# A change to a kernel

A Trainium2 kernel in raw Bass. Each change is traced through the code before it is run; then its result is given, and at the end why.

## The inputs

From the reference program:

~~~python
kernel_name = 'mk_macaron_d1_jaxref_r8_efb70e'
_drawn_inputs = setup_inputs
def setup_inputs(seed: int=0):
    np.random.seed(seed)
    _w = jnp.asarray
    def _L0_attn_setup():
        import jax, jax.numpy as jnp
        import numpy as np
        B, S, D_IN, D_OUT = (4, 256, 128, 128)
        key = jax.random.key(seed)
        k1, k2, k3, k4 = jax.random.split(key, 4)
        scale = 1.0 / np.sqrt(D_IN)
        return {'x': jax.random.normal(k1, (B, S, D_IN), dtype=jnp.float32), 'W_q': jax.random.normal(k2, (D_IN, D_OUT), dtype=jnp.float32) * scale, 'W_k': jax.random.normal(k3, (D_IN, D_OUT), dtype=jnp.float32) * scale, 'W_v': jax.random.normal(k4, (D_IN, D_OUT), dtype=jnp.float32) * scale}
    _L0_attn_in = _L0_attn_setup()
    def _L0_ffn_setup():
        import jax, jax.numpy as jnp
        import numpy as np
        BLOCK = 16
        _GRID = jnp.array([0.0, 0.5, 1.0, 1.5, 2.0, 3.0, 4.0, 6.0], dtype=jnp.float32)
        _MID = jnp.array([0.25, 0.75, 1.25, 1.75, 2.5, 3.5, 5.0], dtype=jnp.float32)
        def fp4_quant_dequant(x):
            shape = x.shape
            xb = x.reshape(shape[:-1] + (shape[-1] // BLOCK, BLOCK))
            scale = jnp.max(jnp.abs(xb), axis=-1, keepdims=True) / 6.0
            scale = jnp.maximum(scale, jnp.float32(1e-12))
            xn = xb / scale
            idx = jnp.searchsorted(_MID, jnp.abs(xn))
            q = _GRID[idx] * jnp.sign(xn) * scale
            return q.reshape(shape)
        def fp4_linear(x, w):
            xq = fp4_quant_dequant(x)
            wq = fp4_quant_dequant(w)
            return jnp.einsum('bsk,nk->bsn', xq, wq)
        key = jax.random.key(seed)
        k1, k2, k3, k4 = jax.random.split(key, 4)
        H, I = (128, 352)
        x = jax.random.normal(k1, (4, 512, H), dtype=jnp.float32)
        w_gate = jax.random.normal(k2, (I, H), dtype=jnp.float32) * 0.02
        w_up = jax.random.normal(k3, (I, H), dtype=jnp.float32) * 0.02
        w_down = jax.random.normal(k4, (H, I), dtype=jnp.float32) * 0.02
        return {'x': x, 'w_gate': w_gate, 'w_up': w_up, 'w_down': w_down}
    _L0_ffn_in = _L0_ffn_setup()
    _d = {'L0_attn_x': _L0_attn_in['x'], 'L0_attn_W_q': _L0_attn_in['W_q'], 'L0_attn_W_k': _L0_attn_in['W_k'], 'L0_attn_W_v': _L0_attn_in['W_v'], 'L0_ffn_w_gate': _L0_ffn_in['w_gate'], 'L0_ffn_w_up': _L0_ffn_in['w_up'], 'L0_ffn_w_down': _L0_ffn_in['w_down']}
    _x0 = _d['L0_attn_x']
    _d['L0_attn_x'] = jax.random.normal(jax.random.fold_in(jax.random.key(seed), 1), (8, 512, 128), dtype=_x0.dtype)
    del _x0
    return _d
def setup_inputs(seed=0):
    import zlib
    import numpy as np
    out = dict(_drawn_inputs(seed))
    spreads = {}
    factors = {'L0_ffn_w_gate': 5.753, 'L0_ffn_w_up': 5.591, 'L0_ffn_w_down': 5.614}
    for name, (base, spread) in spreads.items():
        noise = np.random.default_rng([zlib.crc32(name.encode()), seed]).standard_normal(out[name].shape)
        drawn = base * np.exp(spread * noise) if base else spread * noise
        out[name] = jnp.asarray(drawn.astype(out[name].dtype))
    for name, factor in factors.items():
        out[name] = (out[name] * factor).astype(out[name].dtype)
    return out
~~~

## The kernel

This version passes the check below. Parts that the changes do not touch are left out, as marked.

~~~python
from contextlib import ExitStack
import concourse.bass as bass
from concourse import mybir
F32 = mybir.dt.float32
BF16 = mybir.dt.bfloat16
ALU = mybir.AluOpType
ACT = mybir.ActivationFunctionType
AX = mybir.AxisListType
P = 128
BLOCK = 16
EPS = 1e-5
LEAST_SCALE = 1e-12
ROUND_SQUARE = 0.19 * 2.0 ** 22
ROUND_BASE = 1.125 * 2.0 ** 22
TIE_DOWN = 1.0 + 2.0 ** -21
def macaron_kernel(nc, x, W_q, W_k, W_v, w_gate, w_up, w_down, out):
    B, SEQ, D = x.shape
    F = w_gate.shape[0]
    T = SEQ // P
    NB = D // BLOCK
    FB = F // BLOCK
    FC = -(-F // P)
    FLAST = F - (FC - 1) * P
    WR = 88
# ... lines 25 to 30 stand in the diff
    with ExitStack() as ctx:
        def sb(name, shape, dt=F32):
            return ctx.enter_context(nc.sbuf_tensor(name, shape, dt))
        def bank(name):
            return ctx.enter_context(nc.psum_tensor(name, [P, 512], F32))
        def sem(name):
            return ctx.enter_context(nc.semaphore(name))
        resid = sb("resid", [P, B * T, D])
        ident = sb("ident", [P, P])
# ... lines 40 to 46 left out
        w_raw = [sb("w_gate_raw", [P, WC * D]), sb("w_up_raw", [P, WC * D]), sb("w_down_raw", [P, F])]
        w_amax = sb("w_amax", [P, 3, WC * NB])
        w_nscale = sb("w_nscale", [P, 3, WC * NB])
# ... lines 50 to 56 stand in the diff
        wdT = sb("wdT", [P, FC, D])
        qkv_raw = sb("qkv_raw", [P, 3, P])
        qkT = sb("qkT", [P, 2, P])
        w_qk = sb("w_qk", [P, P])
        w_value = qkv_raw[:, 2, :]
# ... lines 62 to 97 left out
        b_g = ctx.enter_context(nc.psum_tensor("b_g", [P, 2, 512], F32))
        b_u = ctx.enter_context(nc.psum_tensor("b_u", [P, 2, 512], F32))
        b_s = ctx.enter_context(nc.psum_tensor("b_s", [P, 2, 512], F32))
        b_d = bank("b_d")
        s_x0 = sem("x0_loaded")
# ... lines 103 to 112 stand in the diff
        s_wsq = sem("w_sq_ready")
        s_wq4 = sem("w_q4_ready")
        s_wT = sem("w_transposed")
        s_wcopy = sem("w_copied")
# ... lines 117 to 119 left out
        s_qkc = sem("w_qk_copied")
# ... lines 121 to 123 left out
        s_xinv = sem("x_inv_ready")
# ... lines 125 to 127 left out
        s_xsum = sem("x_sum_done")
# ... lines 129 to 165 left out
        s_hq_dve = sem("last_hq_by_vector")
# ... lines 167 to 172 stand in the diff
                self.mean_var = sb(f"{name}_mean_var", [P, T, 2])
# ... lines 174 to 187 left out
        def steps(step, first, last):
            for k in range(first, last + 1):
                step(k, k)
        def loop(eng, step, first, last, unroll):
            with eng.Fori(first, last + 2 - unroll, unroll) as i:
                for u in range(unroll):
# ... lines 194 to 265 stand in the diff
            attend(B - 1, B - 1, (0,))
# ... lines 267 to 270 left out
            weights("table for feed-forward")
# ... lines 272 to 278 stand in the diff
        def pair(k):
# ... lines 280 to 282 left out
        def rows_to_scale(base, b, k, new_rows):
# ... lines 284 to 287 left out
        def rows_to_normalise(base, b, k, new_rows):
            if base == 0:
                return (b + 2, k % 2) if new_rows and seq(k + 2) else None
            m = AHEAD + k // 2
            return (m, m % 2) if k >= 0 and k % 2 == 0 and m < B else None
# ... lines 293 to 308 stand in the diff
            sp.wait_ge(s_before_last, 1)
            sp.dma_start(out_v[:, (B - 2) * T:(B - 1) * T, :], tiles(B - 2)).then_inc(s_out, 16)
            sp.wait_ge(s_ffn, 2 * B - 2)
            sp.dma_start(out_v[:, (B - 3) * T:(B - 2) * T, :], tiles(B - 3)).then_inc(s_out, 16)
            for part, (t, n) in enumerate(((0, 2), (2, 1), (3, 1))):
                at = (B - 1) * T + t
                sp.wait_ge(s_last, part + 1)
                sp.dma_start(out_v[:, at:at + n, :], resid[:, at:at + n, :]).then_inc(s_out, 16)
            sp.wait_ge(s_out, 16 * (B + 2))
# ... lines 318 to 325 stand in the diff
            g.memset(eps[:, :], EPS).then_inc(s_const, 1)
            g.memset(ident[:, :], 0.0).then_inc(s_const, 1)
            g.memset(ident_b[:, :], 0.0).then_inc(s_const, 1)
            g.memset(causal[:, :], 0.0).then_inc(s_const, 1)
            g.memset(hq[:, :, :, F:], 0.0).then_inc(s_const, 1)
            pool.wait_ge(s_const, 8)
            for m in (ident, ident_b):
                g.affine_select(out=m[:, :], in_=m[:, :], compare_op=ALU.not_equal, fill=1.0, base=0,
                                pattern=[[-1, P]], channel_multiplier=1).then_inc(s_const, 1)
# ... lines 335 to 352 stand in the diff
                    w_quotient(m)
                elif piece == "rescale":
                    w_rescale(m)
# ... lines 356 to 382 left out
            def x_add_magic(n):
                pool.wait_ge(s_xmagic, n + 1)
                pool.wait_ge(s_xgrid, n)
                g.tensor_tensor(x_sum[:, :], x_magic[:, :], x_v4[:, :], ALU.add).then_inc(s_xsum, 1)
# ... lines 387 to 406 left out
            def h_rescale(n, j, start, some=(0, 1)):
# ... lines 408 to 411 left out
                for t in some:
                    g.tensor_tensor(hq[:, j, t, 0:F].rearrange("p (n k) -> p n k", k=BLOCK),
                                    h_ngrid[:, j, t * F:(t + 1) * F].rearrange("p (n k) -> p n k", k=BLOCK),
                                    h_nscale[:, j, t * FB:(t + 1) * FB].unsqueeze(2)
                                    .to_broadcast([P, FB, BLOCK]), ALU.mult).then_inc(s_hq, 1)
            def add_down(b):
                pool.wait_ge(s_dout, b + 1)
# ... lines 419 to 425 stand in the diff
                    if 0 in parts:
                        if not start and k == B + 1:
                            h_rescale(2 * g - 3, 1, False, (0,))
                            add_down(b - 4)
                        elif pair(2 * k - 3):
                            h_rescale(2 * g - 3, 1, start and k == 2)
                        if x1:
                            pool.wait_ge(s_xsum, base + x1[0])
                            x_quotient(base + x1[0], x1[1])
                        if not start and k == B:
                            last_h_quotient(2 * g - 1)
                        elif pair(2 * k - 1):
                            h_quotient(2 * g - 1, 1)
                    if 1 in parts:
                        if x1 and not start:
                            x_add_magic(base + x1[0])
                        if x2:
                            inv_std(ffn_norm, base + x2[0], False)
                        if pair(2 * k - 2):
                            h_rescale(2 * g - 2, 0, start and k == 1)
                    if 2 in parts:
                        if x1:
                            if start:
                                pool.wait_ge(s_xT, x1[0] - 1)
                            x_rescale(base + x1[0], xq[:, x1[1], :, :] if start
                                      else late_xq[:, bass.ds(x1[0] * T, T), :])
                        if pair(2 * k):
                            h_quotient(2 * g, 0)
                        if seq(k - 2) and not start and k < B - 1:
                            add_down(b - 2)
                return step
            def att_step(b, k, parts=range(T)):
# ... lines 458 to 467 left out
                if ahead(k - 3) and 3 in parts:
                    pool.wait_ge(s_xsum, B + b - 3)
                    x_quotient(B + b - 3, (k - 3) % 2)
                if ahead(k - 4) and 3 in parts:
                    x_rescale(B + b - 4, late_xq[:, bass.ds((b - 4) * T, T), :])
            def rows(base):
# ... lines 474 to 485 stand in the diff
                        x_rescale(m, xq[:, m % 2, :, :])
                return part
            run_layers(pool, ffn(0), rows(0), att_step, ffn(B), rows(B), weights)
        @block.scalar
        def _(act):
# ... lines 491 to 510 stand in the diff
                for t in some:
                    last = s.activation(xn[:, par, t, :], resid[:, bass.ds(b * T + t, 1), :], ACT.Identity,
                                        bias=ffn_norm.nmean_rstd[:, t:t + 1], scale=ffn_norm.rstd[:, t:t + 1])
                if some[-1] == T - 1:
                    last.then_inc(ffn_norm.s_rows, 1)
            def x_scales(n):
                act.wait_ge(s_xb, 2 * n + 2)
                act.wait_ge(s_xq, n)
                s.activation(x_nscale[:, :].rearrange("p (a c) -> p a c", c=3), x_down_scale[:, :, 0:3], ACT.Copy,
                             scale=-1.0 / TIE_DOWN).then_inc(s_xscale, 1)
            def h_scales(n, j, start):
                act.wait_ge(s_hmath, 2 * n + 2)
                if not start:
                    act.wait_ge(s_hq, 2 * n - 2)
                s.activation(h_nscale[:, j, :], h_down_scale[:, j, :], ACT.Copy, scale=-1.0 / TIE_DOWN).then_inc(s_hns, 1)
            def x_square(n):
                act.wait_ge(s_xv, n + 1)
                s.activation(x_sq[:, :], x_v4[:, :], ACT.Square, scale=ROUND_SQUARE ** 0.5).then_inc(s_xsq, 1)
            def x_square_in_bank(n):
                act.wait_ge(s_xv, n + 1)
                act.wait_ge(s_xqT, n)
                act.wait_ge(s_xgrid, n)
                s.activation(b_x[:, :], x_v4[:, :], ACT.Square, scale=ROUND_SQUARE ** 0.5).then_inc(s_xmagic, 1)
            def x_round_number(n, squares):
                act.wait_ge(s_xsq, squares)
                act.wait_ge(s_xgrid, n)
                s.activation(x_magic[:, :], x_sq[:, :], ACT.Identity, bias=round_base[:, :]).then_inc(s_xmagic, 1)
            def x_copy(n, par, start):
# ... lines 539 to 541 left out
                s.activation(xqT[:, par, :], b_x[:, :], ACT.Copy).then_inc(s_xqT, 1)
            def silu(n, j, start):
# ... lines 544 to 546 left out
                s.activation(sg[:, j, :, :], b_g[:, :, 0:F], ACT.Silu).then_inc(s_silu, 1)
# ... lines 548 to 554 stand in the diff
                    act.wait_ge(s_hgrid, n)
                s.activation(b_s[:, :, 0:F], h_v4[:, j, :].rearrange("p (t f) -> p t f", t=2), ACT.Square,
                             scale=ROUND_SQUARE ** 0.5).then_inc(s_hsq, 1)
            def last_h_square(n):
                for t in range(2):
                    act.wait_ge(s_hv, n + 1 + t)
                    s.activation(b_u[:, t, 0:F], h_v4[:, 1, t * F:(t + 1) * F], ACT.Square,
                                 scale=ROUND_SQUARE ** 0.5).then_inc(s_hsq, 1)
            def h_copy(n, start):
                for t in range(2):
# ... lines 565 to 567 left out
                    s.activation(hqT[:, t, :], b_g[:, t, 0:FC * P], ACT.Copy).then_inc(s_hqT, 1)
            def ffn_finish(n, b, signal):
                act.wait_ge(s_down, 4 * n + 4)
                s.activation(tiles(b), b_d[:, :].rearrange("p (t d) -> p t d", t=T), ACT.Copy).then_inc(signal, 1)
            def down_copy(n):
                act.wait_ge(s_down, 4 * n + 4)
# ... lines 574 to 580 stand in the diff
                    if 0 in parts:
                        if pair(2 * k - 1):
                            h_scales(2 * g - 1, 1, start and k == 1)
                        if x1:
                            x_scales(base + x1[0])
                        if seq(k):
                            silu(2 * g, 0, start and k == 0)
                        if x1:
                            if start:
                                x_square_in_bank(x1[0])
                            else:
# ... lines 592 to 598 stand in the diff
                            last_h_square(2 * g - 1)
                        elif pair(2 * k - 1):
                            h_square(2 * g - 1, 1, "rounded")
                        if seq(k):
                            silu(2 * g + 1, 1, start and k == 0)
# ... lines 604 to 611 stand in the diff
                            ffn_finish(g - 2, b - 2, s_before_last)
                        elif pair(2 * k - 3) and k < B:
# ... lines 614 to 620 stand in the diff
                            h_square(2 * g, 0, "rounded" if k > 0 else "weights" if start else "scores")
                return step
            def weights(piece, m=0):
                if piece == "table for feed-forward":
                    act.wait_ge(s_table, 1)
                    load_table(ACT.Silu)
                elif piece == "square":
# ... lines 628 to 638 stand in the diff
                act.wait_ge(s_pT, n + 1)
                if not first:
                    act.wait_ge(s_o, n - 1)
                w = (i + 1) * P
                s.activation(probsT[:, i % 2, 0:w], b_u[:, i % 2, 0:w], ACT.Copy).then_inc(s_pTc_act, 1)
            def att_step(b, k, parts=range(T)):
                for i in parts:
# ... lines 646 to 655 left out
                    if seq(k + 1):
                        nxt = (k + 1) % 2
                        if i == 0:
# ... lines 659 to 662 left out
                            s.activation(anT[:, nxt, :], b_x[:, :], ACT.Copy).then_inc(s_anTc, 1)
                        if i == 1:
                            act.wait_ge(s_aq, b + 2)
                            s.activation(aqT[:, nxt, :], b_x[:, :], ACT.Copy).then_inc(s_aqT, 1)
                        if i == 3:
# ... lines 668 to 670 left out
                            s.activation(av[:, nxt, :, :], b_x[:, :].rearrange("p (t d) -> p t d", t=T),
                                         ACT.Copy).then_inc(s_av, 1)
                    if i in (2, 3) and seq(k):
                        probs_copy(n - 1, i - 1, k == 0 and i == 2)
# ... lines 675 to 681 stand in the diff
                    if i == 2 and ahead(k - 2):
                        x_normalise(B + b - 2, b - 2, k % 2, (2, 3))
            def rows(base):
                def part(m, stage):
                    if stage == "transpose":
                        x_copy(base + m, m % 2, base + m < 2)
                    elif base > 0:
                        return
                    elif stage == "normalise":
# ... lines 691 to 700 stand in the diff
        def _(dve):
            v = nc.vector
            v.memset(x_amax[:, T * NB:T * NB + 1], 1.0).then_inc(s_xpad, 1)
            def blocks(ap):
# ... lines 705 to 730 stand in the diff
                    dve.wait_ge(norm.s_rstd, 2 * n)
                for t in range(T):
                    last = v.bn_stats(norm.stats[:, t, :], resid[:, bass.ds(b * T + t, 1), :])
                last.then_inc(norm.s_stats, 1)
            def mean_variance(norm):
                for t in range(T):
                    last = v.bn_aggr(norm.mean_var[:, t, :], norm.stats[:, t, :])
                last.then_inc(norm.s_mean_var, 1)
# ... lines 739 to 742 left out
            def x_down(n):
                dve.wait_ge(s_xb, 2 * n + 1)
                dve.wait_ge(s_xscale, n)
                v.tensor_scalar(x_down_scale[:, :, 0:3], x_amax[:, :].rearrange("p (a c) -> p a c", c=3),
                                TIE_DOWN / 6.0, LEAST_SCALE, ALU.mult, ALU.max).then_inc(s_xb, 1)
# ... lines 748 to 773 left out
            def x_take_magic(n):
                dve.wait_ge(s_xsum, n + 1)
                dve.wait_ge(s_xq, n)
                v.tensor_tensor(x_ngrid[:, :], x_magic[:, :], x_sum[:, :], ALU.subtract).then_inc(s_xgrid, 1)
            def x_add_square(n):
                dve.wait_ge(s_xmagic, n + 1)
                dve.wait_ge(s_xgrid, n)
                v.scalar_tensor_tensor(x_sum[:, :], b_x[:, :], ROUND_BASE, x_v4[:, :],
                                       ALU.add, ALU.add).then_inc(s_xsum, 1)
            def x_take_square(n):
                dve.wait_ge(s_xsum, n + 1)
                dve.wait_ge(s_xq, n)
                v.scalar_tensor_tensor(x_ngrid[:, :], b_x[:, :], ROUND_BASE, x_sum[:, :],
                                       ALU.add, ALU.subtract).then_inc(s_xgrid, 1)
# ... lines 788 to 814 left out
            def finish_last():
                for done, bank, t, n in ((8 * B - 2, b_d[:, 0:2 * P], 0, 2), (8 * B - 1, b_x[:, 0:P], 2, 1),
                                         (8 * B, b_s[:, 0, 0:P], 3, 1)):
                    at = (B - 1) * T + t
                    dve.wait_ge(s_down, done)
# ... lines 820 to 826 stand in the diff
                    if 0 in parts:
                        if pair(2 * k - 1):
                            hidden(2 * g - 1, 1)
                        if x1:
# ... lines 831 to 855 left out
                    if 2 in parts:
# ... lines 857 to 874 left out
                        if seq(k) and (start or k < B - 1):
# ... lines 876 to 883 stand in the diff
                dve.wait_ge(s_pT, n + 1)
                if not first:
                    dve.wait_ge(s_o, n - 1)
                w = (i + 1) * P
                v.tensor_copy(probsT[:, i % 2, 0:w], b_u[:, i % 2, 0:w]).then_inc(s_pTc_dve, 1)
            def add_mixed(b, par):
# ... lines 890 to 895 left out
                last.then_inc(s_att, 1)
# ... lines 897 to 941 left out
            def rows(base):
                def part(m, stage):
# ... lines 944 to 950 left out
                    elif stage == "scales":
# ... lines 952 to 954 left out
# ... lines 955 to 961 stand in the diff
        def _(pe):
            t_ = nc.tensor
            pe.wait_ge(s_const, 11)
            def w_transpose(m):
# ... lines 966 to 983 stand in the diff
                elif piece == "qk product":
                    pe.wait_ge(s_qkTc, 1)
                    t_.matmul(b_d[:, 0:P], qkT[:, 0, :], qkT[:, 1, :], start=True, stop=True).then_inc(s_qk, 1)
# ... lines 987 to 990 left out
            def x_transpose(n, rows, start):
# ... lines 992 to 994 left out
                for t in range(T):
                    last = t_.transpose(b_x[:, t * P:(t + 1) * P], rows(t), ident[:, :])
                last.then_inc(s_xT, 1)
            def gate(n, j, g, par, bank):
# ... lines 999 to 1005 stand in the diff
                    if bank == "copied":
                        pe.wait_ge(s_hqT, 2 * n - 7 + t)
                    elif bank == "attention":
                        pe.wait_ge(s_att, B - 1 + t)
                    c = 2 * j + t
# ... lines 1011 to 1025 stand in the diff
                    if last_pair and t == 1:
# ... lines 1027 to 1031 left out
                    for c in range(FC):
                        last = t_.transpose(b_g[:, t, c * P:(c + 1) * P], hq[:, j, t, c * P:(c + 1) * P], ident[:, :])
                    last.then_inc(s_hT, 1)
            def down(n, j, g, b, k, start):
# ... lines 1036 to 1042 stand in the diff
                        pe.wait_ge(s_before_last, 1)
                    elif j == 0 and t == 0:
# ... lines 1045 to 1053 left out
                    for c in range(FC):
                        r = P if c < FC - 1 else FLAST
                        last = t_.matmul(at, hqT[0:r, t, c * P:(c + 1) * P], wdT[0:r, c, :],
                                         start=not start and not before_last and c == 0,
# ... lines 1058 to 1064 stand in the diff
                    if 0 in parts:
                        if seq(k):
                            gate(2 * g, 0, g, k % 2, first_bank if k == 0 else "silu" if k == 1 else "copied")
                    if 1 in parts:
                        if seq(k):
                            up(2 * g, 0, k % 2, start and k == 0)
                        if pair(2 * k - 3):
                            h_transpose(2 * g - 3, 1, False, seq(k), not start and k == B + 1)
                        if seq(k):
                            gate(2 * g + 1, 1, g, k % 2, "silu" if k < 2 else "copied")
                        if not start and k == B - 1:
                            up(2 * g + 1, 1, k % 2, False)
                        if pair(2 * k - 3):
                            down(2 * g - 3, 1, g - 2, b - 2, k - 2, start)
                        if seq(k) and (start or k < B - 1):
# ... lines 1080 to 1086 stand in the diff
                            down(2 * g - 2, 0, g - 1, b - 1, k - 1, start)
                return step
            def scores(n, i, par, b, first):
# ... lines 1090 to 1119 left out
            def att_step(b, k, parts=range(T)):
                nxt = (k + 1) % 2
                for i in parts:
# ... lines 1123 to 1142 left out
                    if seq(k + 1):
                        if i == 0:
# ... lines 1145 to 1147 left out
                            for t in range(T):
                                last = t_.transpose(b_x[:, t * P:(t + 1) * P], an[:, t, :], ident[:, :])
                            last.then_inc(s_anT, 1)
                        if i == 1:
                            pe.wait_ge(s_anTc, b + 2)
# ... lines 1153 to 1158 stand in the diff
                            last.then_inc(s_avp, 1)
# ... lines 1160 to 1166 stand in the diff
                last_ffn(b, k, new_rows, parts)
            def rows(base):
                def part(m, stage):
                    if stage == "transpose":
# ... lines 1171 to 1192 left out
~~~

## The check

Each version is built for the chip and then run in the instruction-level simulator with its race detector on. The run must end, and the outputs must be finite and agree with the reference within bounds. A version can fail by a data race, a semaphore race, a deadlock, NaN or inf, wrong values, a read of memory that it has not written, or a refusal by the build. The simulator fills memory that was never written with NaN and refuses most reads of bytes that still belong to an earlier tile. The race detector takes semaphore waits and drains, with what follows from them, as order. Queue order serves between TensorE's matmuls and transposes, except in the row-tile case below; on another engine it does not order a compute instruction's write after an earlier compute instruction's read, whatever the distance. It also counts as data races, when nothing orders them, two engines on one PSUM bank and 32-partition quadrant, reads included; two matmuls from different row tiles of one tiling mode into one bank and quadrant; and two Pool instructions in which different Q7 cores both read or both write the same 16 partitions, the cores being counted from each operand's start partition. A wait on an engine's compute instruction covers its earlier compute instructions. Most reads of SBUF or PSUM bytes last written under another tensor's name are refused, padding included.

## Change 1, to the kernel above

~~~diff
--- before.py
+++ after.py
@@ -25,6 +25,7 @@
     WC = F // WR
     PAIRS = 2
     AHEAD = 5
+    AWAKE = 10
     assert D == P and T == 4 and WR * WC == F and T * NB + 1 == 33 and 2 * FB == 44
     x_v = x.rearrange("b (t p) d -> p (b t) d", p=P)
     out_v = out.rearrange("b (t p) d -> p (b t) d", p=P)
@@ -50,7 +51,6 @@
         w_down_scale = sb("w_down_scale", [P, 3, WC * NB])
         w_inv = sb("w_inv", [P, 3, WC * NB])
         w_v4 = sb("w_v4", [P, 3, 512])
-        w_sq = sb("w_sq", [P, 3, 512], BF16)
         w_sum = sb("w_sum", [P, 3, 512])
         w_q4 = sb("w_q4", [P, 3, 512])
         wguT = sb("wguT", [P, 2, F])
@@ -103,10 +103,10 @@
         s_x1 = sem("x1_loaded")
         s_x2 = sem("x_rest_loaded")
         s_w = [sem("w_gate_loaded"), sem("w_up_loaded"), sem("w_down_loaded")]
-        s_wqkv = sem("wqkv_loaded")
+        s_wqkv = sem("w_q_and_w_k_loaded")
+        s_wvalue = sem("w_v_loaded")
         s_const = sem("constants_made")
         s_table = sem("tables_loaded")
-        s_wzero = sem("w_raw_zeroed")
         s_wmath = sem("w_math")
         s_wround = sem("w_round_math")
         s_wv = sem("w_v4_ready")
@@ -167,6 +167,10 @@
         s_before_last = sem("sequence_before_last_finished")
         s_last = sem("last_sequence_parts_finished")
         s_out = sem("stored")
+        def w_sq(m):
+            return b_u[:, m, :] if m < 2 else b_d
+        def w_rows(m):
+            return WR if m < 2 else P
         class LayerNorm:
             def __init__(self, name):
                 self.stats = sb(f"{name}_stats", [P, T, 6])
@@ -194,72 +198,72 @@
                     step(i + u, first + u)
         def run_layers(eng, first, first_rows, attend, last, last_rows, weights):
             first_rows(0, "statistics")
-            weights("quantise", 0)
+            weights("largest", 0)
+            weights("inverse", 0)
             first_rows(0, "normalise")
             weights("quotient", 0)
-            first_rows(1, "statistics")
+            weights("largest", 1)
             first_rows(0, "scales")
             weights("square", 0)
-            weights("quantise", 1)
+            weights("inverse", 1)
             weights("round", 0)
+            weights("qk turn")
+            weights("keep awake")
             weights("quotient", 1)
-            first_rows(0, "rounding")
+            first_rows(0, "square")
             weights("rescale", 0)
             weights("square", 1)
             first_rows(0, "grid")
+            weights("qk copy")
             weights("turn", 0)
-            first_rows(1, "normalise")
             weights("copy", 0)
             weights("round", 1)
+            weights("qk product")
             first_rows(0, "transpose")
-            weights("quantise", 2)
             weights("rescale", 1)
-            weights("quotient", 2)
+            weights("qk product copy")
+            first_rows(1, "statistics")
             weights("turn", 1)
             weights("copy", 1)
-            first_rows(1, "scales")
+            first(0, 0, False, (0,))
+            weights("largest", 2)
+            weights("inverse", 2)
+            first_rows(1, "normalise")
+            weights("quotient", 2)
             first_rows(2, "statistics")
             weights("square", 2)
+            first(0, 0, False, (1,))
+            first_rows(2, "normalise")
+            first_rows(1, "scales")
+            first(0, 0, False, (2,))
+            first_rows(1, "square")
+            first_rows(1, "grid")
             weights("round", 2)
-            first_rows(1, "rounding")
-            first_rows(2, "normalise")
-            first_rows(1, "grid")
-            first(0, 0, False, (0,))
             weights("rescale", 2)
-            first_rows(2, "scales")
-            first(0, 0, False, (1,))
+            first(0, 0, False, (3,))
             weights("turn", 2)
             weights("copy", 2)
-            first(0, 0, False, (2,))
-            first_rows(3, "statistics")
-            weights("qk")
-            first_rows(2, "rounding")
-            weights("qk product")
-            first(1, 1, False, (0,))
-            first_rows(3, "normalise")
-            first(1, 1, False, (1,))
-            first_rows(2, "grid")
-            first(1, 1, False, (2,))
+            first(1, 1)
             loop(eng, first, 2, B - 3, 2)
             first(B - 2, B - 2, True, (0,))
             attend(-2, -2, (0, 1, 2))
-            first(B - 2, B - 2, True, (1, 2))
+            first(B - 2, B - 2, True, (1, 2, 3))
             attend(-2, -2, (3,))
             attend(-1, -1, (0,))
             first(B - 1, B - 1, True, (0,))
             attend(-1, -1, (1,))
             first(B - 1, B - 1, True, (1,))
             attend(-1, -1, (2,))
-            first(B - 1, B - 1, True, (2,))
+            first(B - 1, B - 1, True, (2, 3))
             first(B, B, True, (0, 1))
             attend(-1, -1, (3,))
-            first(B, B, True, (2,))
+            first(B, B, True, (2, 3))
             first(B + 1, B + 1, True, (0,))
             attend(0, 0, (0,))
             first(B + 1, B + 1, True, (1,))
             attend(0, 0, (1, 2, 3))
             attend(1, 1, (0, 1, 2))
-            first(B + 1, B + 1, True, (2,))
+            first(B + 1, B + 1, True, (2, 3))
             attend(1, 1, (3,))
             steps(attend, 2, B - 3)
             attend(B - 2, B - 2, (0, 1, 2, 3))
@@ -272,7 +276,7 @@
             attend(B, B, (0, 1, 2))
             last(0, 0, False, (0,))
             attend(B, B, (3,))
-            last(0, 0, False, (1, 2))
+            last(0, 0, False, (1, 2, 3))
             steps(last, 1, B + 1)
         def seq(k):
             return 0 <= k < B
@@ -293,16 +297,10 @@
         @block.sync
         def _(sp):
             sp.dma_start(resid[:, 0:T, :], x_v[:, 0:T, :]).then_inc(s_x0, 16)
-            sp.wait_ge(s_wzero, 2)
-            sp.dma_start(w_raw[0][0:WR, :].rearrange("p (c k) -> p c k", c=WC),
-                         w_gate.rearrange("(c p) k -> p c k", p=WR)).then_inc(s_w[0], 16)
             sp.dma_start(w_raw[1][0:WR, :].rearrange("p (c k) -> p c k", c=WC),
                          w_up.rearrange("(c p) k -> p c k", p=WR)).then_inc(s_w[1], 16)
             sp.dma_start(resid[:, T:2 * T, :], x_v[:, T:2 * T, :]).then_inc(s_x1, 16)
-            sp.dma_start(w_raw[2][:, :], w_down).then_inc(s_w[2], 16)
             sp.dma_start(resid[:, 2 * T:, :], x_v[:, 2 * T:, :]).then_inc(s_x2, 16)
-            for n, w in enumerate((W_q, W_k, W_v)):
-                sp.dma_start(qkv_raw[:, n, :], w).then_inc(s_wqkv, 16)
             with sp.Fori(0, B - 3) as b:
                 sp.wait_ge(s_ffn, b + B + 1)
                 sp.dma_start(out_v[:, bass.ds(b * T, T), :], tiles(b)).then_inc(s_out, 16)
@@ -318,8 +316,6 @@
         @block.gpsimd
         def _(pool):
             g = nc.gpsimd
-            g.memset(w_raw[0][:, :], 0.0).then_inc(s_wzero, 1)
-            g.memset(w_raw[1][:, :], 0.0).then_inc(s_wzero, 1)
             g.memset(minus_half[:, :], -0.5).then_inc(s_const, 1)
             g.memset(round_base[:, :], ROUND_BASE).then_inc(s_const, 1)
             g.memset(minus_one[:, :], -1.0).then_inc(s_const, 1)
@@ -335,18 +331,18 @@
             g.affine_select(out=causal[:, :], in_=causal[:, :], compare_op=ALU.is_ge, fill=-3.0e38, base=0,
                             pattern=[[-1, P]], channel_multiplier=1).then_inc(s_const, 1)
             def w_quotient(m):
-                n = F if m == 2 else WC * D
+                n, r = F if m == 2 else WC * D, w_rows(m)
                 pool.wait_ge(s_wmath, 3 * m + 3)
-                g.tensor_tensor(w_v4[:, m, 0:n].rearrange("p (n k) -> p n k", k=BLOCK),
-                                w_raw[m][:, 0:n].rearrange("p (n k) -> p n k", k=BLOCK),
-                                w_inv[:, m, 0:n // BLOCK].unsqueeze(2).to_broadcast([P, n // BLOCK, BLOCK]),
+                g.tensor_tensor(w_v4[0:r, m, 0:n].rearrange("p (n k) -> p n k", k=BLOCK),
+                                w_raw[m][0:r, 0:n].rearrange("p (n k) -> p n k", k=BLOCK),
+                                w_inv[0:r, m, 0:n // BLOCK].unsqueeze(2).to_broadcast([r, n // BLOCK, BLOCK]),
                                 ALU.mult).then_inc(s_wv, 1)
             def w_rescale(m):
-                n = F if m == 2 else WC * D
+                n, r = F if m == 2 else WC * D, w_rows(m)
                 pool.wait_ge(s_wround, 2 * m + 2)
-                g.tensor_tensor(w_q4[:, m, 0:n].rearrange("p (n k) -> p n k", k=BLOCK),
-                                w_v4[:, m, 0:n].rearrange("p (n k) -> p n k", k=BLOCK),
-                                w_nscale[:, m, 0:n // BLOCK].unsqueeze(2).to_broadcast([P, n // BLOCK, BLOCK]),
+                g.tensor_tensor(w_q4[0:r, m, 0:n].rearrange("p (n k) -> p n k", k=BLOCK),
+                                w_v4[0:r, m, 0:n].rearrange("p (n k) -> p n k", k=BLOCK),
+                                w_nscale[0:r, m, 0:n // BLOCK].unsqueeze(2).to_broadcast([r, n // BLOCK, BLOCK]),
                                 ALU.mult).then_inc(s_wq4, 1)
             def weights(piece, m=0):
                 if piece == "quotient":
@@ -419,7 +415,7 @@
                 g = nc.gpsimd
                 g.tensor_tensor(tiles(b), tiles(b), down_out[:, :, :], ALU.add).then_inc(s_ffn, 1)
             def ffn(base):
-                def step(b, k, new_rows=True, parts=(0, 1, 2)):
+                def step(b, k, new_rows=True, parts=(0, 1, 2, 3)):
                     g = base + b
                     start = base == 0
                     x1, x2 = rows_to_scale(base, b, k, new_rows), rows_to_normalise(base, b, k, new_rows)
@@ -474,12 +470,11 @@
                 def part(m, stage):
                     if base > 0:
                         return
-                    if stage == "statistics":
+                    if stage == "normalise":
                         inv_std(ffn_norm, m, m == 0)
                     elif stage == "scales":
+                        pool.wait_ge(s_xsum, m)
                         x_quotient(m, m % 2)
-                    elif stage == "rounding":
-                        x_add_magic(m)
                     elif stage == "grid":
                         if m >= 2:
                             pool.wait_ge(s_xT, m - 1)
@@ -491,20 +486,29 @@
             s = nc.scalar
             def load_table(function):
                 s.activation(function_of_constant[:, :], minus_half[:, :], function).then_inc(s_table, 1)
+            s.dma_start(w_raw[0][0:WR, :].rearrange("p (c k) -> p c k", c=WC),
+                        w_gate.rearrange("(c p) k -> p c k", p=WR)).then_inc(s_w[0], 16)
+            for n, w in enumerate((W_q, W_k)):
+                s.dma_start(qkv_raw[:, n, :], w).then_inc(s_wqkv, 16)
             act.wait_ge(s_const, 1)
             load_table(ACT.Silu)
+            s.dma_start(w_raw[2][:, :], w_down).then_inc(s_w[2], 16)
+            s.dma_start(qkv_raw[:, 2, :], W_v).then_inc(s_wvalue, 16)
             def w_square(m):
                 act.wait_ge(s_wv, m + 1)
-                n = F if m == 2 else WC * D
-                s.activation(w_sq[:, m, 0:n], w_v4[:, m, 0:n], ACT.Square, scale=ROUND_SQUARE ** 0.5).then_inc(s_wsq, 1)
+                if m == 2:
+                    act.wait_ge(s_qkc, 1)
+                n, r = F if m == 2 else WC * D, w_rows(m)
+                s.activation(w_sq(m)[0:r, 0:n], w_v4[0:r, m, 0:n], ACT.Square,
+                             scale=ROUND_SQUARE ** 0.5).then_inc(s_wsq, 1)
             def w_copy(m):
                 act.wait_ge(s_wT, m + 1)
                 if m < 2:
-                    s.activation(wguT[:, m, :], b_g[:, m, 0:F], ACT.Copy).then_inc(s_wcopy, 1)
+                    s.activation(wguT[:, m, :], b_s[:, m, 0:F], ACT.Copy).then_inc(s_wcopy, 1)
                 else:
-                    s.activation(wdT[:, 0:FC - 1, :], b_s[:, 0, 0:(FC - 1) * P].rearrange("p (c n) -> p c n", n=P),
+                    s.activation(wdT[:, 0:FC - 1, :], b_d[:, 0:(FC - 1) * P].rearrange("p (c n) -> p c n", n=P),
                                  ACT.Copy, scale=0.5).then_inc(s_wcopy, 1)
-                    s.activation(wdT[0:FLAST, FC - 1, :], b_s[0:FLAST, 0, (FC - 1) * P:FC * P],
+                    s.activation(wdT[0:FLAST, FC - 1, :], b_d[0:FLAST, (FC - 1) * P:FC * P],
                                  ACT.Copy, scale=0.5).then_inc(s_wcopy, 1)
             def x_normalise(n, b, par, some=range(T)):
                 act.wait_ge(ffn_norm.s_rstd, 2 * n + 2)
@@ -548,7 +552,7 @@
             def h_square(n, j, bank):
                 act.wait_ge(s_hv, n + 1)
                 if bank == "weights":
-                    act.wait_ge(s_wcopy, 4)
+                    act.wait_ge(s_wcopy, 2)
                 elif bank == "scores":
                     act.wait_ge(s_exp, 4 * B)
                 else:
@@ -574,7 +578,7 @@
                 act.wait_ge(s_ffn, n)
                 s.activation(down_out[:, :, :], b_d[:, :].rearrange("p (t d) -> p t d", t=T), ACT.Copy).then_inc(s_dout, 1)
             def ffn(base):
-                def step(b, k, new_rows=True, parts=(0, 1, 2)):
+                def step(b, k, new_rows=True, parts=(0, 1, 2, 3)):
                     g = base + b
                     start = base == 0
                     x1, x2 = rows_to_scale(base, b, k, new_rows), rows_to_normalise(base, b, k, new_rows)
@@ -592,7 +596,7 @@
                                 x_square(base + x1[0])
                     if 1 in parts:
                         if x1 and not start:
-                            x_round_number(base + x1[0], 4 + x1[0])
+                            x_round_number(base + x1[0], x1[0] + 1)
                         if pair(2 * k - 3):
                             h_copy(2 * g - 3, False)
                         if not start and k == B:
@@ -604,8 +608,8 @@
                         if x2:
                             act.wait_ge(s_xv, base + x2[0] - 1)
                             x_normalise(base + x2[0], x2[0], x2[1])
-                        if seq(k):
-                            h_scales(2 * g, 0, start and k == 0)
+                        if seq(k) and not (start and k == 0):
+                            h_scales(2 * g, 0, False)
                         if pair(2 * k - 3) and start:
                             ffn_finish(g - 2, b - 2, s_ffn)
                         elif k == B:
@@ -614,7 +618,9 @@
                             down_copy(g - 2)
                         if pair(2 * k - 2):
                             h_copy(2 * g - 2, start and k == 1)
-                    if 2 in parts:
+                    if 2 in parts and start and k == 0:
+                        h_scales(2 * g, 0, True)
+                    if 3 in parts:
                         if seq(k + 1) and (start or k > 0):
                             x_copy(g + 1, (k + 1) % 2, start and k < 1)
                         if seq(k):
@@ -628,11 +634,11 @@
                     w_square(m)
                 elif piece == "copy":
                     w_copy(m)
-                elif piece == "qk":
+                elif piece == "qk copy":
                     act.wait_ge(s_qkT, 1)
                     s.activation(qkT[:, :, :], b_d[:, 0:2 * P].rearrange("p (m n) -> p m n", n=P),
                                  ACT.Copy).then_inc(s_qkTc, 1)
-                elif piece == "qk product":
+                elif piece == "qk product copy":
                     act.wait_ge(s_qk, 1)
                     s.activation(w_qk[:, :], b_d[:, 0:P], ACT.Copy, scale=float(D) ** -0.5).then_inc(s_qkc, 1)
             def probs_copy(n, i, first):
@@ -675,7 +681,7 @@
                     if i == 0 and ahead(k - 4):
                         x_scales(B + b - 4)
                         x_square(B + b - 4)
-                        x_round_number(B + b - 4, 3 + b - 3)
+                        x_round_number(B + b - 4, b - 3)
                     if i == 1 and ahead(k - 2):
                         act.wait_ge(s_xv, B + b - 3)
                         x_normalise(B + b - 2, b - 2, k % 2, (0, 1))
@@ -691,10 +697,9 @@
                         if m >= 2:
                             act.wait_ge(s_xv, m - 1)
                         x_normalise(m, m, m % 2)
-                    elif stage == "rounding":
+                    elif stage == "square":
                         x_scales(m)
-                        x_square(m)
-                        x_round_number(m, m + 1)
+                        x_square_in_bank(m)
                 return part
             run_layers(act, ffn(0), rows(0), att_step, ffn(B), rows(B), weights)
         @block.vector
@@ -705,26 +710,28 @@
                 return ap.rearrange("p (n k) -> p n k", k=BLOCK)
             def halves(buffer, j):
                 return buffer[:, j, :].rearrange("p (t f) -> p t f", t=2)
-            def w_quantise(m):
-                n = F if m == 2 else WC * D
+            def w_largest(m):
+                n, r = F if m == 2 else WC * D, w_rows(m)
                 c = n // BLOCK
                 dve.wait_ge(s_w[m], 16)
-                v.tensor_reduce(w_amax[:, m, 0:c], blocks(w_raw[m][:, 0:n]), AX.X, ALU.max,
+                v.tensor_reduce(w_amax[0:r, m, 0:c], blocks(w_raw[m][0:r, 0:n]), AX.X, ALU.max,
                                 apply_absolute_value=True).then_inc(s_wmath, 1)
                 dve.wait_ge(s_wmath, 3 * m + 1)
-                v.tensor_scalar(w_down_scale[:, m, 0:c], w_amax[:, m, 0:c], TIE_DOWN / 6.0, LEAST_SCALE,
+                v.tensor_scalar(w_down_scale[0:r, m, 0:c], w_amax[0:r, m, 0:c], TIE_DOWN / 6.0, LEAST_SCALE,
                                 ALU.mult, ALU.max)
-                v.tensor_scalar(w_nscale[:, m, 0:c], w_amax[:, m, 0:c], -1.0 / 6.0, -LEAST_SCALE,
+                v.tensor_scalar(w_nscale[0:r, m, 0:c], w_amax[0:r, m, 0:c], -1.0 / 6.0, -LEAST_SCALE,
                                 ALU.mult, ALU.min).then_inc(s_wmath, 1)
+            def w_inverse(m):
+                c, r = (F if m == 2 else WC * D) // BLOCK, w_rows(m)
                 dve.wait_ge(s_wmath, 3 * m + 2)
-                v.reciprocal(w_inv[:, m, 0:c], w_down_scale[:, m, 0:c]).then_inc(s_wmath, 1)
+                v.reciprocal(w_inv[0:r, m, 0:c], w_down_scale[0:r, m, 0:c]).then_inc(s_wmath, 1)
             def w_round(m):
-                n = F if m == 2 else WC * D
+                n, r = F if m == 2 else WC * D, w_rows(m)
                 dve.wait_ge(s_wsq, m + 1)
-                v.scalar_tensor_tensor(w_sum[:, m, 0:n], w_sq[:, m, 0:n], ROUND_BASE, w_v4[:, m, 0:n],
+                v.scalar_tensor_tensor(w_sum[0:r, m, 0:n], w_sq(m)[0:r, 0:n], ROUND_BASE, w_v4[0:r, m, 0:n],
                                        ALU.add, ALU.add).then_inc(s_wround, 1)
                 dve.wait_ge(s_wround, 2 * m + 1)
-                v.scalar_tensor_tensor(w_v4[:, m, 0:n], w_sq[:, m, 0:n], ROUND_BASE, w_sum[:, m, 0:n],
+                v.scalar_tensor_tensor(w_v4[0:r, m, 0:n], w_sq(m)[0:r, 0:n], ROUND_BASE, w_sum[0:r, m, 0:n],
                                        ALU.add, ALU.subtract).then_inc(s_wround, 1)
             def moments(norm, n, b, start):
                 if not start:
@@ -820,7 +827,7 @@
                     v.tensor_tensor(resid[:, at:at + n, :], bank.rearrange("p (t d) -> p t d", t=n),
                                     resid[:, at:at + n, :], ALU.add).then_inc(s_last, 1)
             def ffn(base):
-                def step(b, k, new_rows=True, parts=(0, 1, 2)):
+                def step(b, k, new_rows=True, parts=(0, 1, 2, 3)):
                     g = base + b
                     start = base == 0
                     x1, x2 = rows_to_scale(base, b, k, new_rows), rows_to_normalise(base, b, k, new_rows)
@@ -876,8 +883,10 @@
                             h_inverse(2 * g, 0, start and k == 0)
                 return step
             def weights(piece, m=0):
-                if piece == "quantise":
-                    w_quantise(m)
+                if piece == "largest":
+                    w_largest(m)
+                elif piece == "inverse":
+                    w_inverse(m)
                 elif piece == "round":
                     w_round(m)
             def probs_copy(n, i, first):
@@ -955,7 +964,9 @@
                         x_down(m)
                         x_inverse(m)
                     elif stage == "grid":
-                        x_take_magic(m)
+                        x_add_square(m)
+                        dve.wait_ge(s_xsum, m + 1)
+                        x_take_square(m)
                 return part
             run_layers(dve, ffn(0), rows(0), att_step, ffn(B), rows(B), weights)
         @block.tensor
@@ -966,18 +977,22 @@
                 pe.wait_ge(s_wq4, m + 1)
                 if m < 2:
                     for c in range(WC):
-                        last = t_.transpose(b_g[:, m, c * WR:(c + 1) * WR], w_q4[0:WR, m, c * D:(c + 1) * D],
+                        last = t_.transpose(b_s[:, m, c * WR:(c + 1) * WR], w_q4[0:WR, m, c * D:(c + 1) * D],
                                             ident[0:WR, 0:WR])
                 else:
                     for c in range(FC):
                         r = P if c < FC - 1 else FLAST
-                        last = t_.transpose(b_s[0:r, 0, c * P:(c + 1) * P], w_q4[:, m, c * P:c * P + r], ident[:, :])
+                        last = t_.transpose(b_d[0:r, c * P:(c + 1) * P], w_q4[:, m, c * P:c * P + r], ident[:, :])
                 last.then_inc(s_wT, 1)
             def weights(piece, m=0):
                 if piece == "turn":
                     w_transpose(m)
-                elif piece == "qk":
-                    pe.wait_ge(s_wqkv, 48)
+                elif piece == "keep awake":
+                    pe.wait_ge(s_xinv, 1)
+                    for _ in range(AWAKE):
+                        t_.matmul(b_g[:, 1, 0:P], ident[:, :], ident[:, :], start=True, stop=True)
+                elif piece == "qk turn":
+                    pe.wait_ge(s_wqkv, 32)
                     for m in range(2):
                         last = t_.transpose(b_d[:, m * P:(m + 1) * P], qkv_raw[:, m, :], ident[:, :])
                     last.then_inc(s_qkT, 1)
@@ -999,7 +1014,7 @@
                 if j == 0:
                     pe.wait_ge(s_xqT, g + 1)
                 if bank == "weights":
-                    pe.wait_ge(s_wcopy, 2)
+                    pe.wait_ge(s_wcopy, 1)
                 elif bank == "silu":
                     pe.wait_ge(s_silu, n)
                 for t in range(2):
@@ -1011,15 +1026,15 @@
                     last = t_.matmul(b_g[:, t, 0:F], xqT[:, par, c * P:(c + 1) * P], wguT[:, 0, :], start=True, stop=True)
                 last.then_inc(s_gate, 1)
             def up(n, j, par, start):
-                if not start:
+                if start:
+                    pe.wait_ge(s_wcopy, 2)
+                else:
                     pe.wait_ge(s_h, n)
                 for t in range(2):
                     c = 2 * j + t
                     last = t_.matmul(b_u[:, t, 0:F], xqT[:, par, c * P:(c + 1) * P], wguT[:, 1, :], start=True, stop=True)
                 last.then_inc(s_up, 1)
             def h_transpose(n, j, start, after_gate, last_pair=False):
-                if start:
-                    pe.wait_ge(s_wcopy, 4)
                 if after_gate:
                     pe.wait_ge(s_silu, n + 4)
                 for t in range(2):
@@ -1036,7 +1051,7 @@
                 before_last = not start and k == B - 2
                 for t in range(2):
                     if j == 0 and t == 0 and isinstance(g, int) and g == 0:
-                        pe.wait_ge(s_qkc, 1)
+                        pe.wait_ge(s_wcopy, 4)
                     elif j == 0 and t == 0 and (start or k == 0):
                         pe.wait_ge(s_ffn, g)
                     elif j == 0 and t == 0 and k == B - 1:
@@ -1058,7 +1073,7 @@
                                          stop=(c == FC - 1))
                     last.then_inc(s_down, 1)
             def ffn(base):
-                def step(b, k, new_rows=True, parts=(0, 1, 2)):
+                def step(b, k, new_rows=True, parts=(0, 1, 2, 3)):
                     g = base + b
                     start = base == 0
                     first_bank = "weights" if start else "attention"
@@ -1080,7 +1095,7 @@
                             up(2 * g + 1, 1, k % 2, False)
                         if pair(2 * k - 2):
                             h_transpose(2 * g - 2, 0, start and k == 1, seq(k))
-                    if 2 in parts:
+                    if 3 in parts:
                         if seq(k + 1) and (start or k > 0):
                             x_transpose(g + 1, early_rows((k + 1) % 2) if start else late_rows(b + 1), False)
                         if pair(2 * k - 2):
@@ -1153,6 +1168,8 @@
                             t_.matmul(b_x[:, :], w_qk[:, :], anT[:, nxt, :], start=True, stop=True).then_inc(s_aq, 1)
                         if i == 2:
                             pe.wait_ge(s_aqT, b + 2)
+                            if k == -1:
+                                pe.wait_ge(s_wvalue, 16)
                             for t in range(T):
                                 last = t_.matmul(b_x[:, t * P:(t + 1) * P], anT[:, nxt, t * P:(t + 1) * P], w_value,
                                                  start=True, stop=True)
@@ -1160,7 +1177,7 @@
                         if i == 3 and k >= 0:
                             scores(n + 1, 0, nxt, b + 1, False)
             last_ffn = ffn(B)
-            def ffn_after_attention(b, k, new_rows=True, parts=(0, 1, 2)):
+            def ffn_after_attention(b, k, new_rows=True, parts=(0, 1, 2, 3)):
                 if k == 0 and 1 in parts:
                     pe.wait_ge(s_pTc_act, 2 * B)
                     pe.wait_ge(s_pTc_dve, 2 * B)
~~~

### Trace

**Step 1: hunks in order.**
- `AWAKE = 10` is added. SBUF tensor `w_sq` (BF16) goes. `w_sq(m)` now returns `b_u[:, m, :]` or `b_d`, and `w_rows(m)` is 88 or 128.
- Semaphores: `s_wzero` goes, `s_wvalue` comes, and `s_wqkv` now covers two loads.
- `run_layers`: new prologue order. "quantise" splits into "largest"/"inverse", rows 2 and 3 move partly into the steps, and part 3 is added.
- Sync: the w_gate, w_down and W_q/k/v loads move to the Activation queue. Pool: the two `w_raw` memsets go, and weight operands are cut to `[0:r]`.
- Pool rows: `inv_std` moves to "normalise", `x_quotient` gets `s_xsum >= m`, and `x_add_magic` goes.
- ACT: squares go to PSUM, weight copies read `b_s`/`b_d`, and `s_xsq` counts drop by 3. `h_scales(0)` moves to part 2; `x_copy` and `h_square` move to part 3.
- DVE: split functions; "grid" uses `x_add_square`/`x_take_square`.
- PE: transposes go to `b_s`/`b_d`, the keep-awake matmuls use `b_g[:, 1, 0:P]`, and `s_wcopy` waits change (gate 1, up 2, down 4, none in `h_transpose`). `s_wvalue` is waited at k == -1.

**Step 2: unwritten rows 88..127.** With the memsets gone, does anything read them? The reduce reads `w_raw[m][0:r, 0:n]`. The scales, the reciprocal, Pool's quotient and rescale, the square and both round instructions all use `0:r`. The transpose reads `w_q4[0:WR, ...]`. For m=2, r=128, n=352, and `w_down` fills all 128x352. No read reaches rows 88..127 of gate or up. For m<2, n = 4*128 = 512, exactly one bank.

**Step 3: operand legality.** `w_sq(m)` is written by ACT and read by DVE as one fp32 PSUM input, the other being `w_v4` or `w_sum` in SBUF. The Trainium skill's PSUM page allows a VectorE instruction only one PSUM tensor input, and that holds. Pool touches only `w_v4`, `w_raw`, `w_inv` and `w_nscale`. The square becoming fp32 instead of bf16 gives the arithmetic that `x_square_in_bank` and `x_add_square` already use on the activations: `(sq + ROUND_BASE) + v4`, then the subtraction.

**Step 4: `s_wmath`.** DVE order: largest0 gives 1, 2; inverse0 3; largest1 4, 5; inverse1 6; largest2 7, 8; inverse2 9. Pool waits for 3m+3 = 3, 6, 9. These match.

**Step 5: `b_u`.** Square(0) and square(1) use banks 0 and 1; can `up(0)` overwrite while DVE reads? `up` with start waits `s_wcopy >= 2`. That comes after `w_copy(1)`, which waits `s_wT >= 2`, from transposes that wait `s_wq4 >= 2`, from Pool's rescale(1), which waits `s_wround >= 4`. DVE's last read of bank 1 made that 4, so the chain closes it.

**Step 6: `b_s`.** Transposes use banks 0 and 1, each copied by ACT after `s_wT`. While ACT copies bank 0, PE may write bank 1, a different bank. `h_square(0, ..., "weights")` waits `s_wcopy >= 2` before rewriting both. Removing `w_down` from `b_s` makes 2 enough.

**Step 7: `b_d`.** There are five users in turn.
- PE qk turn, columns 0:256, after `s_wqkv >= 32` (both loads full).
- ACT copy after `s_qkT`; PE product after `s_qkTc`; ACT copy giving `s_qkc`.
- ACT square(2), after `act.wait_ge(s_qkc, 1)`; DVE round(2).
- Transposes of `w_down` after `s_wq4 >= 3`, hence after `s_wround >= 6`; ACT copies to `s_wcopy` 4.
- First `down`, with g == 0 an int at `first(1, 1)`, waits `s_wcopy >= 4`.

No overlap exists. That wait also covers `wdT`, so the wait dropped from `h_transpose` leaves no unordered reader of it. `w_qk` is covered too, since its copy precedes on ACT.

**Step 8: `b_g`.** Ten matmuls write bank 1; `ident` was covered by `s_const >= 11`. The first gate follows on PE with `start=True`, and TensorE matmuls complete in program order. ACT reads `b_g` only in `silu`, after gate. `gate(0)` needs only `wguT[:, 0, :]`, and `s_wcopy >= 1` is that copy.

**Step 9: `b_x` and rows 0, 1.** `x_square_in_bank(0)` waits `s_xv >= 1` and zeros. DVE adds after `s_xmagic >= 1`, and takes after `s_xsum >= 1`. Pool's rescale needs the grid, so the transpose into `b_x`, which needs `xq`, comes later; the exact wait of `x_transpose` is left out. Row 1's square waits `s_xqT >= 1` and `s_xgrid >= 1`. `x_v4` is single: `x_quotient(1)` waits `s_xsum >= 1`, and `add_square(0)` itself waited for ACT's read through `s_xmagic`. That closes both readers.

**Step 10: row hand-over.** Formerly rows 0..2 were scaled in the prologue and the loop at b=2 took row 4 for normalising, `(b + 2, k % 2)`. Now `first(1, 1)` has new rows: normalise row 3 at parity 1. `rows_to_scale` is left out; the former schedule implies b+1, hence row 2. Rows 0, 1 are scaled and 0..2 normalised before it, so nothing is skipped. ACT's wait there is `s_xv >= 2`, met by rows 0 and 1.

**Step 11: `s_xsq`.** `x_square` no longer runs in the prologue, so 3 increments vanish. Late squares: b=4 is the first, waiting b-3 = 1; in the last layer row x1 waits x1+1 against the former 4+x1. Both fell by 3.

**Step 12: can the new order deadlock?** Tight stretch after `first(0, 0, False, (0,))`:
- Pool: inv_std(1), quotient2, inv_std(2), x_quotient(1), h_quotient(0), x_rescale(1), rescale2.
- ACT: silu(0), normalise(1), square2, silu(1), normalise(2), h_scales(0), x_scales(1), square(1), x_copy(1), h_square(0), copy2.
- DVE: largest2, inverse2, stats(2), hidden(0), row 1 scales, h math, grid(1), round2.
- PE: gate(0), up(0), gate(1), up(1), x_transpose(1), turn2.

Stats(2) waits `s_rstd >= 4`, from inv_std(1), which needs stats(1) and the earlier normalise(0). Square2 waits quotient2, earlier on Pool. `h_scales(0)` waits DVE's h math, which needs `up(0)` and `silu(0)`. `x_copy(1)` waits `x_transpose(1)`, which needs grid(1); DVE reaches it without `h_square`, because printed part 2 ends at `h_inverse`, whose output `h_quotient` and then `h_square` need. No cycle shows. Keeping `h_scales` at part 1 would have placed it before normalise(2); its move is consistent.

**Step 13: part 3 and W_v.** Every split call that had part 2 now also issues part 3: (1, 2, 3), (2, 3), and the lone (3,) for k=0. Defaults include 3. `w_value` is first read with k+1 == 0, where PE waits `s_wvalue >= 16`.

**Step 14: weighing.** No fault was found. The riskiest new access is the chain of users on `b_d`; `act.wait_ge(s_qkc, 1)`, `s_wround` through `s_wq4`, and `pe.wait_ge(s_wcopy, 4)` close it. What remains open is left-out waits of DVE's steps and `x_transpose`. The forecast is a pass.

Verdict before the run: it passes the check (chance of passing: 87 in 100).

### Result

The version passed the check. It also gave the right result on a Trainium2 chip.

## Why change 1 passed

A near version failed with a semaphore race:

~~~text
SemaphoreRace: PE (I-3103) waits for semaphore $106 wqkv_loaded >= 32, which can be met by Activation (I-735) (incremented it to 16), Activation (I-736) (incremented it to 32) and also by Activation (I-736) (incremented it to 32), Activation (I-740) (incremented it to 48): on hardware the wait may pass after either.
~~~

From that version to this one:

~~~diff
--- before.py
+++ after.py
@@ -104,5 +104,6 @@
         s_x2 = sem("x_rest_loaded")
         s_w = [sem("w_gate_loaded"), sem("w_up_loaded"), sem("w_down_loaded")]
-        s_wqkv = sem("wqkv_loaded")
+        s_wqkv = sem("w_q_and_w_k_loaded")
+        s_wvalue = sem("w_v_loaded")
         s_const = sem("constants_made")
         s_table = sem("tables_loaded")
@@ -493,5 +494,5 @@
             load_table(ACT.Silu)
             s.dma_start(w_raw[2][:, :], w_down).then_inc(s_w[2], 16)
-            s.dma_start(qkv_raw[:, 2, :], W_v).then_inc(s_wqkv, 16)
+            s.dma_start(qkv_raw[:, 2, :], W_v).then_inc(s_wvalue, 16)
             def w_square(m):
                 act.wait_ge(s_wv, m + 1)
@@ -1168,4 +1169,6 @@
                         if i == 2:
                             pe.wait_ge(s_aqT, b + 2)
+                            if k == -1:
+                                pe.wait_ge(s_wvalue, 16)
                             for t in range(T):
                                 last = t_.matmul(b_x[:, t * P:(t + 1) * P], anT[:, nxt, t * P:(t + 1) * P], w_value,
~~~

The easiest place to break is the count on `s_wqkv`. W_q, W_k and W_v now go out on the Activation queue, with w_gate and w_down, but the early "qk turn" needs only W_q and W_k and waits `pe.wait_ge(s_wqkv, 32)`.

That 32 means "both landed" only if every other increment of the semaphore is ordered after the wait or after those two loads' increments. The line that keeps it so is `s.dma_start(qkv_raw[:, 2, :], W_v).then_inc(s_wvalue, 16)`. The first reader of `w_value` then has its own `pe.wait_ge(s_wvalue, 16)`, at `k == -1`.

In the near version W_v raised `s_wqkv` too. The message names three Activation increments, likely W_q (I-735), W_k (I-736) and W_v (I-740). Any two make 32, so PE could transpose `qkv_raw` before one of the two landed.

The kernel before the change also put three loads on one semaphore, but waited for 48, which only all three reach.

The deciding rule is in the message. The Trainium skill's DMA page gives the chip's reason: in-flight DMAs sharing a semaphore can fill each other's count, so a wait for less than their total does not tell which of them landed. Wrong data in the near version on a chip: not run.

The trace in hindsight. The forecast was right. Step 7 decided it, with `s_wqkv >= 32` read as "both loads full"; step 13 supplied the W_v side. Neither said that a third load on that semaphore, ordered after neither the wait nor the other two, would spoil the 32.

Step 8 is false in "ACT reads `b_g` only in `silu`": `h_copy` also reads it, through `b_g[:, t, 0:FC * P]`. Both follow the keep-awake matmuls and a later gate, so the conclusion stands. Step 3's list of what Pool touches leaves out `w_q4`, which `w_rescale` writes; it is an SBUF tensor too, so the legality it concluded stands.

Step 10 guessed `rows_to_scale` from the former schedule. Steps 9 and 12 rested partly on left-out DVE steps and `x_transpose` waits. The passing run settles these doubts for the check; the chip run gave the right result.

To carry over. When an early consumer is changed to wait for only some of the loads on a semaphore, check that any other load that raises that semaphore is ordered after the wait or after the increments it counts, and that the load split off has its own wait before its first reader.
